# Denser interleaving of the dense expert's matmuls with the rank-count matmuls in the routing phase, with matching evacuation points on the vector engine

A Trainium2 kernel in raw Bass, reviewed for correctness before it was run.

## The reference

~~~python
import numpy as np
import jax
import jax.numpy as jnp
def _softmax(x, axis=-1):
    return jax.nn.softmax(x, axis=axis)
def _gelu(x):
    return jax.nn.gelu(x, approximate=True)
def _silu(x):
    return jax.nn.silu(x)
def _sigmoid(x):
    return jax.nn.sigmoid(x)
def _layernorm(x, axis=-1, eps=1e-05):
    m = jnp.mean(x, axis=axis, keepdims=True)
    v = jnp.var(x, axis=axis, keepdims=True)
    return (x - m) / jnp.sqrt(v + eps)
def _scatter_add(tgt, idx, src, axis=0):
    return tgt.at[idx].add(src)
def _segment_sum(src, seg, n):
    return jax.ops.segment_sum(src, seg, n)
kernel_name = 'mk_hybrid_d1_jaxref_r8_1b7d6d'
def setup_inputs(seed: int=0):
    np.random.seed(seed)
    _w = jnp.asarray
    def _L0_attn_a_setup():
        import jax, jax.numpy as jnp
        import numpy as np
        HIDDEN = 128
        N_HEAD = 16
        HEAD_DIM = HIDDEN // N_HEAD
        BATCH = 1
        SEQ = 512
        THETA = 10000.0
        def _rope_cos_sin(seq_len, head_dim, dtype=jnp.float32):
            inv_freq = 1.0 / THETA ** (jnp.arange(0, head_dim, 2, dtype=dtype) / head_dim)
            t = jnp.arange(seq_len, dtype=dtype)
            freqs = jnp.outer(t, inv_freq)
            return (jnp.cos(freqs), jnp.sin(freqs))
        def _apply_rope(x, cos, sin):
            x2 = x.reshape(*x.shape[:-1], -1, 2)
            x_re, x_im = (x2[..., 0], x2[..., 1])
            c = cos[None, :, None, :]
            s = sin[None, :, None, :]
            out_re = x_re * c - x_im * s
            out_im = x_re * s + x_im * c
            out = jnp.stack([out_re, out_im], axis=-1)
            return out.reshape(x.shape)
        key = jax.random.key(seed)
        kx, kq, kk, kv = jax.random.split(key, 4)
        scale = 1.0 / np.sqrt(HIDDEN)
        return {'x': jax.random.normal(kx, (BATCH, SEQ, HIDDEN), dtype=jnp.float32), 'wq': jax.random.normal(kq, (HIDDEN, HIDDEN), dtype=jnp.float32) * scale, 'wk': jax.random.normal(kk, (HIDDEN, HIDDEN), dtype=jnp.float32) * scale, 'wv': jax.random.normal(kv, (HIDDEN, HIDDEN), dtype=jnp.float32) * scale}
    _L0_attn_a_in = _L0_attn_a_setup()
    def _L0_attn_b_setup():
        import jax, jax.numpy as jnp
        import numpy as np
        D_MODEL = 128
        D_STATE = 128
        D_CONV = 4
        EXPAND = 2
        HEADDIM = 64
        CHUNK = 32
        D_INNER = EXPAND * D_MODEL
        NHEADS = D_INNER // HEADDIM
        CONV_DIM = D_INNER + 2 * D_STATE
        D_IN_PROJ = 2 * D_INNER + 2 * D_STATE + NHEADS
        EPS = 1e-05
        def rmsnorm(x, w, eps=EPS):
            return x * jax.lax.rsqrt(jnp.mean(x * x, axis=-1, keepdims=True) + eps) * w
        def _ssd(xd, a, Bm, Cm):
            b, l, h, p = xd.shape
            n = Bm.shape[-1]
            nc = l // CHUNK
            xd = xd.reshape(b, nc, CHUNK, h, p)
            a = a.reshape(b, nc, CHUNK, h).transpose(0, 3, 1, 2)
            Bm = Bm.reshape(b, nc, CHUNK, n)
            Cm = Cm.reshape(b, nc, CHUNK, n)
            a_cs = jnp.cumsum(a, axis=-1)
            diff = a_cs[..., :, None] - a_cs[..., None, :]
            mask = jnp.tril(jnp.ones((CHUNK, CHUNK), bool))
            Lm = jnp.exp(jnp.where(mask, diff, 0.0)) * mask
            Y_diag = jnp.einsum('bcln,bcsn,bhcls,bcshp->bclhp', Cm, Bm, Lm, xd)
            decay_states = jnp.exp(a_cs[..., -1:] - a_cs)
            states = jnp.einsum('bcln,bhcl,bclhp->bchpn', Bm, decay_states, xd)
            tot = jnp.pad(a_cs[..., -1], ((0, 0), (0, 0), (1, 0)))
            tot_cs = jnp.cumsum(tot, axis=-1)
            dchunk = tot_cs[..., :, None] - tot_cs[..., None, :]
            cmask = jnp.tril(jnp.ones((nc + 1, nc + 1), bool))
            dchunk = jnp.exp(jnp.where(cmask, dchunk, 0.0)) * cmask
            states = jnp.concatenate([jnp.zeros_like(states[:, :1]), states], axis=1)
            new_states = jnp.einsum('bhzc,bchpn->bzhpn', dchunk, states)
            init_states = new_states[:, :-1]
            Y_off = jnp.einsum('bcln,bchpn,bhcl->bclhp', Cm, init_states, jnp.exp(a_cs))
            return (Y_diag + Y_off).reshape(b, l, h, p)
        key = jax.random.key(seed)
        ks = jax.random.split(key, 8)
        B, L = (2, 256)
        def w(k, shape, sc=0.02):
            return jax.random.normal(k, shape, jnp.float32) * sc
        return {'x': jax.random.normal(ks[0], (B, L, D_MODEL), jnp.float32), 'norm_w': jnp.ones((D_MODEL,), jnp.float32), 'in_proj_w': w(ks[1], (D_IN_PROJ, D_MODEL)), 'conv_w': w(ks[2], (CONV_DIM, 1, D_CONV), 0.2), 'conv_b': jnp.zeros((CONV_DIM,), jnp.float32), 'dt_bias': w(ks[3], (NHEADS,), 1.0), 'A_log': jnp.log(1.0 + 15.0 * jax.random.uniform(ks[4], (NHEADS,), jnp.float32)), 'D': jnp.ones((NHEADS,), jnp.float32), 'gnorm_w': jnp.ones((D_INNER,), jnp.float32), 'out_proj_w': w(ks[5], (D_MODEL, D_INNER))}
    _L0_attn_b_in = _L0_attn_b_setup()
    def _L0_ffn_setup():
        import math
        import jax, jax.numpy as jnp
        import numpy as np
        D_MODEL = 128
        D_FF = 512
        N_EXPERTS = 8
        CAPACITY_FACTOR = 1.25
        L, B = (64, 8)
        def _route(tokens, router_w):
            T = tokens.shape[0]
            E = router_w.shape[0]
            capacity = int(math.ceil(T / E * CAPACITY_FACTOR))
            logits = tokens @ router_w.T
            probs = jax.nn.softmax(logits, axis=-1)
            top1_idx = jnp.argmax(probs, axis=-1)
            top1_prob = jnp.max(probs, axis=-1)
            order = jnp.lexsort((-top1_prob, top1_idx))
            sorted_e = top1_idx[order]
            counts = jnp.bincount(top1_idx, length=E)
            start = jnp.cumsum(counts) - counts
            pos_in_group = jnp.arange(T) - start[sorted_e]
            keep_sorted = pos_in_group < capacity
            keep = jnp.zeros((T,), bool).at[order].set(keep_sorted)
            return jnp.where(keep, top1_idx, 0).astype(jnp.int32)
        key = jax.random.key(seed)
        ks = jax.random.split(key, 6)
        s_in = 1.0 / math.sqrt(D_MODEL)
        s_ff = 1.0 / math.sqrt(D_FF)
        return {'x': jax.random.normal(ks[0], (L, B, D_MODEL), dtype=jnp.float32), 'router_w': jax.random.uniform(ks[1], (N_EXPERTS, D_MODEL), minval=-s_in, maxval=s_in), 'W1': jax.random.uniform(ks[2], (N_EXPERTS, D_MODEL, D_FF), minval=-s_in, maxval=s_in), 'b1': jax.random.uniform(ks[3], (N_EXPERTS, D_FF), minval=-s_in, maxval=s_in), 'W2': jax.random.uniform(ks[4], (N_EXPERTS, D_FF, D_MODEL), minval=-s_ff, maxval=s_ff), 'b2': jax.random.uniform(ks[5], (N_EXPERTS, D_MODEL), minval=-s_ff, maxval=s_ff)}
    _L0_ffn_in = _L0_ffn_setup()
    _d = {'L0_attn_a_x': _L0_attn_a_in['x'], 'L0_attn_a_wq': _L0_attn_a_in['wq'], 'L0_attn_a_wk': _L0_attn_a_in['wk'], 'L0_attn_a_wv': _L0_attn_a_in['wv'], 'L0_attn_b_norm_w': _L0_attn_b_in['norm_w'], 'L0_attn_b_in_proj_w': _L0_attn_b_in['in_proj_w'], 'L0_attn_b_conv_w': _L0_attn_b_in['conv_w'], 'L0_attn_b_conv_b': _L0_attn_b_in['conv_b'], 'L0_attn_b_dt_bias': _L0_attn_b_in['dt_bias'], 'L0_attn_b_A_log': _L0_attn_b_in['A_log'], 'L0_attn_b_D': _L0_attn_b_in['D'], 'L0_attn_b_gnorm_w': _L0_attn_b_in['gnorm_w'], 'L0_attn_b_out_proj_w': _L0_attn_b_in['out_proj_w'], 'L0_ffn_router_w': _L0_ffn_in['router_w'], 'L0_ffn_W1': _L0_ffn_in['W1'], 'L0_ffn_b1': _L0_ffn_in['b1'], 'L0_ffn_W2': _L0_ffn_in['W2'], 'L0_ffn_b2': _L0_ffn_in['b2']}
    _x0 = _d['L0_attn_a_x']
    _d['L0_attn_a_x'] = jax.random.normal(jax.random.fold_in(jax.random.key(seed), 1), (2, 1024, 128), dtype=_x0.dtype)
    del _x0
    return _d
def reference(L0_attn_a_x, L0_attn_a_wq, L0_attn_a_wk, L0_attn_a_wv, L0_attn_b_norm_w, L0_attn_b_in_proj_w, L0_attn_b_conv_w, L0_attn_b_conv_b, L0_attn_b_dt_bias, L0_attn_b_A_log, L0_attn_b_D, L0_attn_b_gnorm_w, L0_attn_b_out_proj_w, L0_ffn_router_w, L0_ffn_W1, L0_ffn_b1, L0_ffn_W2, L0_ffn_b2):
    def _L0_attn_a_ref(x, wq, wk, wv):
        import jax, jax.numpy as jnp
        import numpy as np
        HIDDEN = 128
        N_HEAD = 16
        HEAD_DIM = HIDDEN // N_HEAD
        BATCH = 1
        SEQ = 512
        THETA = 10000.0
        def _rope_cos_sin(seq_len, head_dim, dtype=jnp.float32):
            inv_freq = 1.0 / THETA ** (jnp.arange(0, head_dim, 2, dtype=dtype) / head_dim)
            t = jnp.arange(seq_len, dtype=dtype)
            freqs = jnp.outer(t, inv_freq)
            return (jnp.cos(freqs), jnp.sin(freqs))
        def _apply_rope(x, cos, sin):
            x2 = x.reshape(*x.shape[:-1], -1, 2)
            x_re, x_im = (x2[..., 0], x2[..., 1])
            c = cos[None, :, None, :]
            s = sin[None, :, None, :]
            out_re = x_re * c - x_im * s
            out_im = x_re * s + x_im * c
            out = jnp.stack([out_re, out_im], axis=-1)
            return out.reshape(x.shape)
        B, S, _ = x.shape
        xq = (x @ wq.T).reshape(B, S, N_HEAD, HEAD_DIM).astype(jnp.float32)
        xk = (x @ wk.T).reshape(B, S, N_HEAD, HEAD_DIM).astype(jnp.float32)
        xv = (x @ wv.T).reshape(B, S, N_HEAD, HEAD_DIM).astype(jnp.float32)
        cos, sin = _rope_cos_sin(S, HEAD_DIM)
        q = _apply_rope(xq, cos, sin)
        k = _apply_rope(xk, cos, sin)
        scores = jnp.einsum('bqhd,bkhd->bhqk', q, k) / jnp.sqrt(jnp.asarray(HEAD_DIM, dtype=q.dtype))
        attn = jax.nn.softmax(scores, axis=-1)
        out = jnp.einsum('bhqk,bkhd->bqhd', attn, xv)
        return out.reshape(B, S, N_HEAD * HEAD_DIM)
    def _L0_attn_b_ref(x, norm_w, in_proj_w, conv_w, conv_b, dt_bias, A_log, D, gnorm_w, out_proj_w):
        import jax, jax.numpy as jnp
        import numpy as np
        D_MODEL = 128
        D_STATE = 128
        D_CONV = 4
        EXPAND = 2
        HEADDIM = 64
        CHUNK = 32
        D_INNER = EXPAND * D_MODEL
        NHEADS = D_INNER // HEADDIM
        CONV_DIM = D_INNER + 2 * D_STATE
        D_IN_PROJ = 2 * D_INNER + 2 * D_STATE + NHEADS
        EPS = 1e-05
        def rmsnorm(x, w, eps=EPS):
            return x * jax.lax.rsqrt(jnp.mean(x * x, axis=-1, keepdims=True) + eps) * w
        def _ssd(xd, a, Bm, Cm):
            b, l, h, p = xd.shape
            n = Bm.shape[-1]
            nc = l // CHUNK
            xd = xd.reshape(b, nc, CHUNK, h, p)
            a = a.reshape(b, nc, CHUNK, h).transpose(0, 3, 1, 2)
            Bm = Bm.reshape(b, nc, CHUNK, n)
            Cm = Cm.reshape(b, nc, CHUNK, n)
            a_cs = jnp.cumsum(a, axis=-1)
            diff = a_cs[..., :, None] - a_cs[..., None, :]
            mask = jnp.tril(jnp.ones((CHUNK, CHUNK), bool))
            Lm = jnp.exp(jnp.where(mask, diff, 0.0)) * mask
            Y_diag = jnp.einsum('bcln,bcsn,bhcls,bcshp->bclhp', Cm, Bm, Lm, xd)
            decay_states = jnp.exp(a_cs[..., -1:] - a_cs)
            states = jnp.einsum('bcln,bhcl,bclhp->bchpn', Bm, decay_states, xd)
            tot = jnp.pad(a_cs[..., -1], ((0, 0), (0, 0), (1, 0)))
            tot_cs = jnp.cumsum(tot, axis=-1)
            dchunk = tot_cs[..., :, None] - tot_cs[..., None, :]
            cmask = jnp.tril(jnp.ones((nc + 1, nc + 1), bool))
            dchunk = jnp.exp(jnp.where(cmask, dchunk, 0.0)) * cmask
            states = jnp.concatenate([jnp.zeros_like(states[:, :1]), states], axis=1)
            new_states = jnp.einsum('bhzc,bchpn->bzhpn', dchunk, states)
            init_states = new_states[:, :-1]
            Y_off = jnp.einsum('bcln,bchpn,bhcl->bclhp', Cm, init_states, jnp.exp(a_cs))
            return (Y_diag + Y_off).reshape(b, l, h, p)
        res = x
        u = rmsnorm(x, norm_w)
        zxbcdt = u @ in_proj_w.T
        z, xBC, dt = jnp.split(zxbcdt, [D_INNER, D_INNER + CONV_DIM], axis=-1)
        xBC_t = jnp.pad(xBC.transpose(0, 2, 1), ((0, 0), (0, 0), (D_CONV - 1, 0)))
        conv = jax.lax.conv_general_dilated(xBC_t, conv_w, (1,), 'VALID', dimension_numbers=('NCH', 'OIH', 'NCH'), feature_group_count=CONV_DIM)
        xBC = jax.nn.silu(conv.transpose(0, 2, 1) + conv_b)
        xs, Bm, Cm = jnp.split(xBC, [D_INNER, D_INNER + D_STATE], axis=-1)
        dt = jax.nn.softplus(dt + dt_bias)
        A = -jnp.exp(A_log)
        xh = xs.reshape(xs.shape[0], xs.shape[1], NHEADS, HEADDIM)
        y = _ssd(xh * dt[..., None], dt * A, Bm, Cm)
        y = y + D[None, None, :, None] * xh
        y = y.reshape(xs.shape)
        y = rmsnorm(y * jax.nn.silu(z), gnorm_w)
        return res + y @ out_proj_w.T
    def _L0_ffn_ref(x, router_w, W1, b1, W2, b2):
        import math
        import jax, jax.numpy as jnp
        import numpy as np
        D_MODEL = 128
        D_FF = 512
        N_EXPERTS = 8
        CAPACITY_FACTOR = 1.25
        L, B = (64, 8)
        def _route(tokens, router_w):
            T = tokens.shape[0]
            E = router_w.shape[0]
            capacity = int(math.ceil(T / E * CAPACITY_FACTOR))
            logits = tokens @ router_w.T
            probs = jax.nn.softmax(logits, axis=-1)
            top1_idx = jnp.argmax(probs, axis=-1)
            top1_prob = jnp.max(probs, axis=-1)
            order = jnp.lexsort((-top1_prob, top1_idx))
            sorted_e = top1_idx[order]
            counts = jnp.bincount(top1_idx, length=E)
            start = jnp.cumsum(counts) - counts
            pos_in_group = jnp.arange(T) - start[sorted_e]
            keep_sorted = pos_in_group < capacity
            keep = jnp.zeros((T,), bool).at[order].set(keep_sorted)
            return jnp.where(keep, top1_idx, 0).astype(jnp.int32)
        Lx, Bx, D = x.shape
        T = Lx * Bx
        E = router_w.shape[0]
        tokens = x.reshape(T, D)
        final_e = _route(tokens, router_w)
        out = jnp.zeros_like(tokens)
        for e in range(E):
            h = jax.nn.relu(tokens @ W1[e] + b1[e])
            y = h @ W2[e] + b2[e]
            out = out + jnp.where((final_e == e)[:, None], y, 0.0)
        return out.reshape(Lx, Bx, D)
    x = L0_attn_a_x
    x = x + _L0_attn_a_ref(_layernorm(x, axis=-1), L0_attn_a_wq, L0_attn_a_wk, L0_attn_a_wv)
    x = x + _L0_ffn_ref(_layernorm(x, axis=-1), L0_ffn_router_w, L0_ffn_W1, L0_ffn_b1, L0_ffn_W2, L0_ffn_b2)
    x = x + _L0_attn_b_ref(_layernorm(x, axis=-1), L0_attn_b_norm_w, L0_attn_b_in_proj_w, L0_attn_b_conv_w, L0_attn_b_conv_b, L0_attn_b_dt_bias, L0_attn_b_A_log, L0_attn_b_D, L0_attn_b_gnorm_w, L0_attn_b_out_proj_w)
    x = x + _L0_ffn_ref(_layernorm(x, axis=-1), L0_ffn_router_w, L0_ffn_W1, L0_ffn_b1, L0_ffn_W2, L0_ffn_b2)
    return x
_drawn_inputs = setup_inputs
def setup_inputs(seed=0):
    import zlib
    import numpy as np
    out = dict(_drawn_inputs(seed))
    spreads = {'L0_attn_b_norm_w': (1.0, 0.2),
     'L0_attn_b_conv_b': (0.0, 0.1),
     'L0_attn_b_D': (1.0, 0.2),
     'L0_attn_b_gnorm_w': (1.0, 0.2)}
    factors = {'L0_attn_b_dt_bias': 6.076, 'L0_attn_b_A_log': 8.0}
    for name, (base, spread) in spreads.items():
        noise = np.random.default_rng([zlib.crc32(name.encode()), seed]).standard_normal(out[name].shape)
        drawn = base * np.exp(spread * noise) if base else spread * noise
        out[name] = jnp.asarray(drawn.astype(out[name].dtype))
    for name, factor in factors.items():
        out[name] = (out[name] * factor).astype(out[name].dtype)
    return out
~~~

## The kernel before

This version passed the check below.

Parts that the change does not touch are left out, as marked.

~~~python
from contextlib import ExitStack
import concourse.bass as bass
from concourse import mybir
F32 = mybir.dt.float32
BF16 = mybir.dt.bfloat16
U32 = mybir.dt.uint32
ALU = mybir.AluOpType
ACT = mybir.ActivationFunctionType
AX = mybir.AxisListType
P = 128
BATCH, SEQ, D = 2, 1024, 128
TOK = BATCH * SEQ
TILES = TOK // P
BT = SEQ // P
HEADS, HD = 16, 8
UNITS = BATCH * HEADS
EPS = 1e-5
EXPERTS, FF = 8, 512
FT = FF // P
CAP = 320
CT = 3
SLOTS = (EXPERTS - 1) * CAP
ROWS = SLOTS + TOK
ROW = D + 1
FILL = 112
QUAD = 32
EARLY = 3
STEPS = 4 * TILES
RANK_RING = 6
INNER, STATE, TAPS = 256, 128, 4
SHEADS, SW = 4, 64
XC = INNER // P
CONV = XC + 2
PROJ = 2 * INNER + 2 * STATE + SHEADS
LAST = P - 1
TINY = 1e-9
PARTS = 3
SROWS = PARTS * PARTS * HD
KROWS = 96
ATT_SCALE = float(HD) ** -0.5
FINISH = 5
ROWS_OUT = 9
RING = 4
LOADS = PARTS + 1
HALF = 512
VCOL = 32
UCOL = HD + 1
PAIRS = UNITS // 2
def bass_hybrid(nc, t, out, stage=9):
    ctx = ExitStack()
    with ctx:
        def sb(name, shape, dt=F32):
            return ctx.enter_context(nc.sbuf_tensor(name, shape, dt))
        def pb(name, shape, dt=F32):
            return ctx.enter_context(nc.psum_tensor(name, shape, dt))
        def sem(name):
            return ctx.enter_context(nc.semaphore(name))
        def dram(name, shape, dt=F32):
            return nc.dram_tensor(name, shape, dt, kind="Internal").ap()
# ... lines 60 to 112 left out
        def sb(name, shape, dt=F32):
            return scope.enter_context(nc.sbuf_tensor(name, shape, dt))
# ... lines 115 to 445 left out
        def _(pool):
# ... lines 447 to 497 left out
            def body(g, where):
                for j in range(4):
                    n = 4 * g + j
                    past(pool, s_pv, 4 * (4 * g + j - 1))
                    pool.tensor_tensor(vstage[:, j % 2, :, (j % 2) * UCOL:(j % 2) * UCOL + HD],
                                       values[:, bass.ds(4 * g + j, 1), :, :].rearrange("p u t d -> p (u t) d"),
                                       zeros[:, 0:BT * HD].rearrange("p (t d) -> p t d", t=BT), ALU.add).then_inc(s_vst, 1)
                    if j % 2 == 0 and (where > 0 or j > 0):
                        weigh(2 * g + j // 2 - 1)
                    if where < 2 or j < 2:
                        max_parts(n + 2, j)
                    if where == 2 and j == 2 and stage >= 1:
                        rsqrt(1, rstd, [0])
            groups(pool, body)
# ... lines 512 to 530 left out
            def state_space(k):
# ... lines 532 to 536 left out
                def segments(i):
                    T = chunk_tile(i)
# ... lines 539 to 545 left out
                for i in range(TILES + 3):
# ... lines 547 to 559 left out
                    if i >= 3:
                        T = chunk_tile(i - 3)
# ... lines 562 to 570 left out
        def _(dve):
# ... lines 572 to 604 left out
                dve.wait_ge(s_p2, n)
                dve.tensor_tensor(rope_a[:, n % RING, :], rope_b[:, n % RING, :], part(n, 1), ALU.subtract).then_inc(s_r2, 1)
            dve.wait_ge(s_const, 32)
            for n in range(1, 8 + 3):
                if n <= 8:
                    rope_products(n)
                if n >= 3:
                    second_rest(n - 2)
                if n == 3:
                    dve.memset(ka[:].bitcast(F32), 0.0).then_inc(s_init, 1)
            def maxima(n, j, tiles):
                past(dve, s_pl, 4 * (n - 1) - 2)
                for i in tiles:
                    dve.wait_ge(s_ms, BT * n + i + 1)
                    dve.tensor_reduce(negmax[:, j % 2, i:i + 1], mbank[:, i % 2, :], AX.X, ALU.max,
                                      negate=True).then_inc(s_mx, 1)
            def finish(p):
                dve.wait_ge(s_ot, p + 1)
                past(dve, s_at, p)
                for qh in range(2):
                    src = bank[7].rearrange("p (b e q c) -> p b q c e", b=4, e=2, q=2)[:, :, qh, 0:2 * UCOL, :]
                    dve.tensor_reduce(osum[:, qh * 4:(qh + 1) * 4, :], src, AX.X, ALU.add).then_inc(s_oa, 1)
                dve.wait_ge(s_oa, 2 * p + 2)
                dve.reciprocal(orec[:], osum[:].rearrange("p t (u c) -> p t u c", u=2)[:, :, :, HD]).then_inc(s_od, 1)
            def residual(b):
                tl = slice(b * BT, (b + 1) * BT)
                dve.wait_ge(s_at, HEADS // 2 * (b + 1))
                link(dve.tensor_tensor(x[:, tl, :].rearrange("p t (h d) -> p t h d", h=HEADS),
                                       x[:, tl, :].rearrange("p t (h d) -> p t h d", h=HEADS),
                                       att[:, b * HEADS:(b + 1) * HEADS, :, :].rearrange("p h t d -> p t h d"), ALU.add))
            maxima(0, 0, range(BT))
            maxima(1, 1, range(BT))
            def body(g, where):
                for j in range(4):
                    n = 4 * g + j
                    ahead = where < 2 or j < 2
                    if ahead:
                        maxima(n + 2, j, range(FINISH))
                    if j % 2 == 0 and (where > 0 or j > 0):
                        finish(2 * g + j // 2 - 1)
                    if where == 2 and j == 0:
                        residual(0)
                    if where == 2 and j == 1 and stage >= 1:
                        layernorm(0, 1)
                    if where == 2 and j == 2 and stage >= 1:
                        normalise(0, 1)
                    if ahead:
                        maxima(n + 2, j, range(FINISH, BT))
            groups(dve, body)
            finish(PAIRS - 1)
            residual(1)
            def experts(f, k):
                if f == 0:
                    layernorm(1, k)
                    normalise(1, k)
                else:
                    for b in range(BATCH):
                        layernorm(b, k)
                    for b in range(BATCH):
                        normalise(b, k)
                top, total_e, prob, left_of, rank, chosen, place, base, elsewhere = (r8[:, i, :] for i in range(9))
                wide = [P, TILES, EXPERTS]
                dve.wait_ge(s_rt, f + 1)
                logits = bank[4].rearrange("p (c q e) -> p q c e", c=4, q=4)[:, :, :, 0:EXPERTS]
                link(dve.tensor_reduce(top.rearrange("p (q c) -> p q c", q=4), logits, AX.X, ALU.max))
                link_to(dve.tensor_tensor(z_log[:].rearrange("p (q c) e -> p q c e", q=4), logits,
                                          top.rearrange("p (q c) -> p q c", q=4).unsqueeze(3).to_broadcast([P, 4, 4, EXPERTS]),
                                          ALU.subtract), s_zl, f + 1)
                if f == 0:
                    dve.wait_ge(s_moew, 16 * 6)
                leftb = left[:].unsqueeze(1).to_broadcast(wide)
                link(dve.scalar_tensor_tensor(w_log[:], z_log[:], 0.0, leftb, ALU.is_equal, ALU.mult))
                dve.wait_ge(s_el, f + 1)
                dve.tensor_reduce(left_of, w_log[:], AX.X, ALU.max)
                link(dve.tensor_reduce(total_e, e_log[:], AX.X, ALU.add))
                link(dve.reciprocal(prob, total_e))
                for c in range(4):
                    dve.tensor_tensor(diag[:, 4 * c:4 * c + 4, :], ident[:].unsqueeze(1).to_broadcast([P, 4, P]),
                                      prob[:, 4 * c:4 * c + 4].unsqueeze(2).to_broadcast([P, 4, P]), ALU.mult).then_inc(s_dg, 1)
                dve.tensor_tensor(onehot[:], leftb, left_of.unsqueeze(2).to_broadcast(wide), ALU.is_equal).then_inc(s_oh, 1)
                dve.tensor_scalar(elsewhere, left_of, float(EXPERTS), None, ALU.is_lt)
                link(dve.scalar_tensor_tensor(base, left_of, -float(CAP), own_row[:], ALU.mult, ALU.subtract))
                link(dve.tensor_scalar(base, base, float(SLOTS), None, ALU.add))
                if f == 0:
                    dve.tensor_scalar(xn[:, :, D], own_row[:], -float(SLOTS), None, ALU.add)
                def slots(g):
                    tl = slice(4 * g, 4 * g + 4)
                    dve.wait_ge(s_rk, STEPS * f + TILES * (g + 1))
                    link(dve.tensor_tensor(w_log[:, tl, :], bank[g][:, 0:4 * EXPERTS].rearrange("p (t e) -> p t e", t=4),
                                           onehot[:, tl, :], ALU.mult))
                    link(dve.tensor_reduce(rank[:, tl], w_log[:, tl, :], AX.X, ALU.add))
                    dve.scalar_tensor_tensor(chosen[:, tl], rank[:, tl], float(CAP), elsewhere[:, tl], ALU.is_lt, ALU.mult)
                    link(dve.tensor_tensor(place[:, tl], rank[:, tl], base[:, tl], ALU.add))
                    link(dve.tensor_tensor(place[:, tl], place[:, tl], chosen[:, tl], ALU.mult))
                    dve.tensor_tensor(slot[:, tl], place[:, tl], own_row[:, tl], ALU.add).then_inc(s_slot, 1)
                for n in range(STEPS):
                    g, j = n // TILES, n % TILES
                    if j == 0:
                        dve.wait_ge(s_pwc, 4 * f + g + 1)
                    past(dve, s_rk, STEPS * f + max(0, n - RANK_RING + 1))
                    pj = prob[:, j:j + 1]
                    columns = prow[:, g * HALF:(g + 1) * HALF]
                    if j // 4 == g:
                        own = (3 - j % 4) * P
                        ins = dve.scalar_tensor_tensor(before[:, n % RANK_RING, :], columns, pj, tri_tiny[:, own:own + HALF], ALU.subtract, ALU.is_lt)
                    else:
                        ins = dve.tensor_scalar(before[:, n % RANK_RING, :], columns, pj, None, ALU.is_lt if g < j // 4 else ALU.is_le)
                    ins.then_inc(s_bf, 1)
                    if g > 0 and j == 3:
                        slots(g - 1)
                    if n in (27, 51):
                        y_out(f, n // 51)
                slots(3)
                y_out(f, 2)
                y_out(f, 3)
                for e in range(1, EXPERTS):
                    sorted_out(f, e)
                    if e > 1:
                        for i in (1, 3):
                            hidden_out(f, e - 1, i)
                    if e > 2:
                        y_out(f, 3 + e - 2)
                for i in (1, 3):
                    hidden_out(f, EXPERTS - 1, i)
                y_out(f, 3 + EXPERTS - 2)
                y_out(f, 3 + EXPERTS - 1)
            def sorted_out(f, e):
                dve.wait_ge(s_st, (EXPERTS - 1) * f + e)
                dve.tensor_copy(sortedT[:, (e - 1) * CAP:e * CAP], bank[(4, 7)[e % 2]][:, 0:CAP]).then_inc(s_stc, 1)
                dve.wait_ge(s_srt[e], 32 * (f + 1))
                dve.tensor_copy(dest[:, e, 0:2], sorted_x[:, e, 0:2, D])
                dve.tensor_copy(dest[0:CAP - 2 * P, e, 2:3], sorted_x[0:CAP - 2 * P, e, 2, D:ROW]).then_inc(s_dest, 1)
            def add_experts(f, groups_of_tiles):
                for g in groups_of_tiles:
                    dve.wait_ge(s_ga[g], 16 * (f + 1))
                    ins = dve.tensor_tensor(x[:, 4 * g:4 * g + 4, :], x[:, 4 * g:4 * g + 4, :],
                                            gathered[:, 4 * g:4 * g + 4, :], ALU.add)
                link(ins)
            def link_to(ins, semaphore, value):
                ins.then_inc(semaphore, 1)
                dve.wait_ge(semaphore, value)
            def hidden_out(f, e, i):
                h = hs(f, e, i)
                dve.wait_ge(s_h, h + 1)
                dve.wait_ge(s_y, ys(f, 3) if e == 1 else ys(f, 3 + e - 2) + 1)
                dve.tensor_scalar(hidden[:, e % 2, i, 0:CAP], bank[i][:, 0:CAP], b1T[:, e * FT + i:e * FT + i + 1], 0.0,
                                  ALU.add, ALU.max).then_inc(s_hv, 1)
            def y_out(f, i):
                yi = ys(f, i)
                dve.wait_ge(s_y, yi + 1)
                if yi >= 2:
                    dve.wait_ge(*after_store[yi - 2])
                if i < 4:
                    dve.tensor_tensor(y_sb[:, yi % 2, :, :], bank[6].rearrange("p (m d) -> p m d", m=4),
                                      b2[:, 0, :].unsqueeze(1).to_broadcast([P, 4, D]), ALU.add).then_inc(s_yc, 1)
                else:
                    e = i - 3
                    src = bank[5 + e % 2].rearrange("p (m d) -> p m d", m=4)
                    dve.tensor_tensor(y_sb[:, yi % 2, 0:2, :], src[:, 0:2, :],
                                      b2[:, e, :].unsqueeze(1).to_broadcast([P, 2, D]), ALU.add)
                    dve.tensor_tensor(y_sb[0:CAP - 2 * P, yi % 2, 2, :], src[0:CAP - 2 * P, 2, :],
                                      b2[0:CAP - 2 * P, e, :], ALU.add).then_inc(s_yc, 1)
            def softplus():
                v, e, z, z2, p, q = (sp_tmp[:, i, :] for i in range(6))
                by_head = "p (t h) -> p t h"
                dve.wait_ge(m_dt, 1)
                link(dve.tensor_tensor(v.rearrange("p (q c h) -> p q c h", q=4, c=4),
                                       bank[4].rearrange("p (c q h) -> p q c h", c=4, q=4)[:, :, :, 0:SHEADS],
                                       dt_bias[:].unsqueeze(1).unsqueeze(1).to_broadcast([P, 4, 4, SHEADS]), ALU.add))
                dve.scalar_tensor_tensor(q, v, -1.0, v, ALU.mult, ALU.min).then_inc(m_dt, 1)
                dve.wait_ge(m_de, 1)
                link(dve.tensor_scalar(z2, e, 2.0, None, ALU.add))
                link(dve.reciprocal(p, z2))
                link(dve.tensor_tensor(z, e, p, ALU.mult))
                link(dve.tensor_tensor(z2, z, z, ALU.mult))
                link(dve.tensor_scalar(p, z2, 1.0 / 17, None, ALU.mult))
                for n in range(15, 1, -2):
                    link(dve.scalar_tensor_tensor(p, p, 1.0 / n, z2, ALU.add, ALU.mult))
                link(dve.scalar_tensor_tensor(q, p, 1.0, z, ALU.add, ALU.mult))
                link(dve.tensor_scalar(q, q, 2.0, None, ALU.mult))
                link(dve.scalar_tensor_tensor(dt[:].rearrange("p t h -> p (t h)"), v, 0.0, q, ALU.max, ALU.add))
                dve.tensor_tensor(log_decay[:], dt[:], neg_a[:].unsqueeze(1).to_broadcast([P, TILES, SHEADS]),
                                  ALU.mult).then_inc(m_dec, 1)
            def state_space(k):
                for b in range(BATCH):
                    add_experts(0, [2 * b, 2 * b + 1])
                    layernorm(b, k)
                for b in range(BATCH):
                    tl = slice(b * BT, (b + 1) * BT)
                    dve.wait_ge(s_rstd, 2 * k + b + 1)
                    link(dve.tensor_tensor(rms[:, tl], meanvar[:, tl, 1], rstd[:, tl], ALU.mult))
                    link(dve.tensor_tensor(rms[:, tl], rms[:, tl], rstd[:, tl], ALU.mult))
                    dve.tensor_scalar(rms[:, tl], rms[:, tl], EPS, None, ALU.add).then_inc(s_ln, 1)
                for b in range(BATCH):
                    for i in range(b * BT, (b + 1) * BT):
                        ins = dve.tensor_scalar(xn[:, i, 0:D], x[:, i, :], meanvar[:, i, 0:1], rstd[:, i:i + 1],
                                                ALU.subtract, ALU.mult)
                    ins.then_inc(m_xn, 1)
                dve.wait_ge(s_nega, 1)
                link(dve.tensor_scalar(neg_a[:], neg_a[:], -1.0, None, ALU.mult))
                softplus()
                def convolve(u):
                    h, b, c = convolved(u)
                    dve.wait_ge(m_tap, u + 1)
                    for w in range(1, TAPS):
                        ins = dve.scalar_tensor_tensor(conv_out(u), before_conv[:, c, b, h * HALF + w:h * HALF + w + HALF],
                                                       conv_w[:, c, w:w + 1], conv_out(u), ALU.mult, ALU.add)
                        if w < TAPS - 1:
                            link(ins)
                    ins.then_inc(m_conv, 1)
                for u in range(CONV * BATCH):
                    convolve(u)
                def chunk_a(i):
                    T, r = chunk_tile(i), i % 2
                    wide = [P, SHEADS, P]
                    thin = [P, SHEADS, SW]
                    dve.wait_ge(m_g, i + 1)
                    dve.tensor_tensor(cb[:, r, :], bank[1][:, 0:P], upto[:], ALU.mult).then_inc(m_gm, 1)
                    dve.wait_ge(m_B, i + 1)
                    past(dve, m_y, i - 1)
                    past(dve, m_xdd, i - 1)
                    dve.tensor_tensor(xd[:, r, :, :], bank[0][:, 0:INNER].rearrange("p (h w) -> p h w", h=SHEADS),
# ... lines 827 to 857 left out
                def chunk_c(i):
                    T = chunk_tile(i)
# ... lines 860 to 862 left out
                def chunk_d(i):
                    T = chunk_tile(i)
# ... lines 865 to 894 left out
        def _(act):
# ... lines 896 to 922 left out
            def body(g, where):
                for j in range(4):
                    n = 4 * g + j
                    for i in range(16):
# ... lines 927 to 929 left out
                        act.activation(probs[:, (i // 2) % 4, (i % 2) * HALF:(i % 2 + 1) * HALF], bank[4 + i % 2],
                                       ACT.Exp, scale=ATT_SCALE).then_inc(s_pr, 1)
                        if i == 2 and j % 2 == 0 and (where > 0 or j > 0):
                            o_copy(2 * g + j // 2 - 1)
                        if i == ROWS_OUT and (where < 2 or j < 3):
                            rows_out(n + 1, j + 1)
            def rows_out(n, j):
# ... lines 937 to 950 left out
            def experts(f, k):
# ... lines 952 to 960 left out
                for i in range(16):
                    g = i // FT
                    if i == EARLY:
                        for c in range(4):
                            act.wait_ge(s_pw, 4 * f + c + 1)
                            act.activation(prow[:, c * HALF:(c + 1) * HALF], bank[c], ACT.Copy).then_inc(s_pwc, 1)
                    if g >= 2 and i % FT == 0:
                        act.wait_ge(s_y, ys(f, g - 2) + 1)
                    relu(f, 0, i, HALF, bank[(5, 7)[i % 2]], hidden[:, g % 2, i % FT, :])
# ... lines 970 to 1061 left out
        def _(pe):
# ... lines 1063 to 1110 left out
            def scores(n, slot, i):
                if i == 0:
                    pe.wait_ge(s_mrow, 16 * PARTS * (n + 1))
                past(pe, s_pr, 16 * n + i - 1)
                pe.matmul(bank[4 + i % 2], ka[0:KROWS + PARTS, slot, (i // 2) * P:(i // 2 + 1) * P],
                          qa[0:KROWS + PARTS, slot, (i % 2) * HALF:(i % 2 + 1) * HALF], start=True, stop=True).then_inc(s_sc, 1)
            def values_product(n, vslot, k, p=0):
                if k == 0:
                    pe.wait_ge(s_vst, n + 1)
                    if vslot == 0:
                        past(pe, s_oc, p)
                pe.wait_ge(s_pr, 16 * n + 4 * k + 4)
                for e in range(2):
                    for h in range(2):
                        q = VCOL * (2 * e + h)
                        ins = pe.matmul(bank[6][q:q + VCOL, :], vstage[:, vslot, 2 * k + e, :],
                                        probs[:, (2 * k + e) % 4, h * HALF:(h + 1) * HALF],
                                        start=(k == 0 and vslot == 0), stop=(k == 3 and vslot == 1))
                ins.then_inc(s_pv, 1)
            def out_transpose(p, maxima_out):
                pe.wait_ge(s_oc, p + 1)
                past(pe, s_oa, 2 * p)
                pe.wait_ge(s_mc, maxima_out)
                for k in range(4):
                    ins = pe.transpose(bank[7][:, k * P:(k + 1) * P], o_sb[:, k * P:(k + 1) * P], ident[:])
                ins.then_inc(s_ot, 1)
            for i in range(BT):
                max_scores(0, 0, i, 0)
            max_transpose(0, 0)
            for i in range(BT):
                max_scores(1, 1, i, 0)
            def body(g, where):
                for j in range(4):
                    n = 4 * g + j
                    ahead = where < 2 or j < 2
                    turn = g + (j + 2) // 4
                    for k in range(4):
                        scores(n, j, 4 * k)
                        scores(n, j, 4 * k + 1)
                        if k > 0:
                            values_product(n, j % 2, k - 1, 2 * g + j // 2)
                        elif where > 0 or j > 0:
                            values_product(n - 1, (j + 1) % 2, 3)
                        scores(n, j, 4 * k + 2)
                        scores(n, j, 4 * k + 3)
                        if ahead:
                            max_scores(n + 2, (j + 2) % 4, 2 * k, turn)
                            max_scores(n + 2, (j + 2) % 4, 2 * k + 1, turn)
                        if k == 1 and (where < 2 or j < 3):
                            max_transpose(n + 1, 2 * g + (j - 1) // 2)
                        if k == 2 and j % 2 == 0 and (where > 0 or j > 0):
                            out_transpose(2 * g + j // 2 - 1, n + 2)
            pe.wait_ge(s_ones, 1)
            groups(pe, body)
            values_product(UNITS - 1, 1, 3)
            out_transpose(PAIRS - 1, UNITS)
            def experts(f, k):
                if f == 0:
                    pe.wait_ge(s_moew, 16 * 6)
                    pe.transpose(bank[5][:, 0:EXPERTS], router[:], ident[0:EXPERTS, 0:EXPERTS])
                    pe.transpose(bank[5][:, P:P + EXPERTS * FT], b1rows[:], ident[0:EXPERTS * FT, 0:EXPERTS * FT]).then_inc(s_wt, 1)
                transpose_tiles(k, xn)
                pe.wait_ge(s_wtc, 3)
                for q in range(4):
                    pe.wait_ge(s_trc, 4 * k + q + 1)
                    ins = pe.matmul(bank[4][q * QUAD:(q + 1) * QUAD, :], routerT[:], xnT[:, q * HALF:(q + 1) * HALF],
                                    start=True, stop=True)
                ins.then_inc(s_lt, 1)
                pe.wait_ge(s_lc, f + 1)
                for c in range(4):
                    ins = pe.transpose(bank[4][:, c * P:(c + 1) * P], prow[:, c * P:(c + 1) * P], ident[:])
                ins.then_inc(s_rt, 1)
                pe.wait_ge(s_ew, 32 * EXPERTS)
                def dense_hidden(i):
                    h = hs(f, 0, i)
                    if i >= 2:
                        pe.wait_ge(s_ha, acts(f) + i - 1)
                    pe.matmul(bank[(5, 7)[i % 2]], w1[:, 0, (i % FT) * P:(i % FT + 1) * P],
                              xnT[:, (i // FT) * HALF:(i // FT + 1) * HALF], start=True, stop=True).then_inc(s_h, 1)
                def dense_out(i):
                    g = i // 4
                    pe.wait_ge(s_ha, acts(f) + 4 * g + 4)
                    if i % 4 == 0:
                        past(pe, s_yc, ys(f, g))
                    for c in range(FT):
                        ins = pe.matmul(bank[6][:, (i % 4) * D:(i % 4 + 1) * D],
                                        hidden[:, g % 2, c, (i % 4) * P:(i % 4 + 1) * P], w2[:, 0, c, :],
                                        start=(c == 0), stop=(c == FT - 1))
                    if i % 4 == 3:
                        ins.then_inc(s_y, 1)
                dense = ([(dense_hidden, i) for i in range(2 * FT)] + [(dense_out, i) for i in range(4)] +
                         [(dense_hidden, i) for i in range(2 * FT, 3 * FT)] + [(dense_out, i) for i in range(4, 8)] +
                         [(dense_hidden, i) for i in range(3 * FT, 4 * FT)] + [(dense_out, i) for i in range(8, 16)])
                for step, i in dense[:EARLY]:
                    step(i)
                for c in range(4):
                    pe.wait_ge(s_dg, 4 * f + c + 1)
                    pe.matmul(bank[c], ones[:], diag[:, 4 * c:4 * c + 4, :].rearrange("p t n -> p (t n)"),
                              start=True, stop=True).then_inc(s_pw, 1)
                pe.wait_ge(s_oh, f + 1)
                for n in range(STEPS):
                    g, j = n // TILES, n % TILES
                    if j == 0:
                        pe.wait_ge(s_pwc, 4 * f + g + 1)
                    pe.wait_ge(s_bf, STEPS * f + n + 1)
                    for i in range(4):
                        ins = pe.matmul(bank[g][:, i * EXPERTS:(i + 1) * EXPERTS], before[:, n % RANK_RING, i * P:(i + 1) * P],
                                        onehot[:, j, :], start=(j == 0 and i == 0), stop=(j == TILES - 1),
                                        skip_group_check=True)
                    ins.then_inc(s_rk, 1)
                    if n % 3 == 3 - 1 and EARLY + n // 3 < 32:
                        step, i = dense[EARLY + n // 3]
                        step(i)
                for step, i in dense[EARLY + STEPS // 3:]:
                    step(i)
                def sorted_in(e):
                    pe.wait_ge(s_srt[e], 32 * (f + 1))
                    if e == 1:
                        pe.wait_ge(s_ha, acts(f) + 16)
                    elif e > 2:
                        pe.wait_ge(s_stc, (EXPERTS - 1) * f + e - 2)
                    for m in range(CT):
                        n = min(P, CAP - m * P)
                        ins = pe.transpose(bank[(4, 7)[e % 2]][:, m * P:m * P + n], sorted_x[0:n, e, m, 0:D], ident[0:n, 0:n])
                    ins.then_inc(s_st, 1)
                def sparse_hidden(e):
                    pe.wait_ge(s_stc, (EXPERTS - 1) * f + e)
                    if e == 1:
                        pe.wait_ge(s_slot, 4 * f + 4)
                    for i in range(FT):
                        if e > 1:
                            if i % 2 == 0:
                                pe.wait_ge(s_ha, acts(f) + 16 + 2 * (e - 2) + i // 2 + 1)
                            else:
                                pe.wait_ge(s_hv, 2 * (EXPERTS - 1) * f + 2 * (e - 2) + i // 2 + 1)
                        pe.matmul(bank[i][:, 0:CAP], w1[:, e, i * P:(i + 1) * P], sortedT[:, (e - 1) * CAP:e * CAP],
                                  start=True, stop=True).then_inc(s_h, 1)
                def sparse_out(e):
                    pe.wait_ge(s_ha, acts(f) + 16 + 2 * e)
                    pe.wait_ge(s_hv, 2 * (EXPERTS - 1) * f + 2 * e)
                    pe.wait_ge(s_yc, ys(f, 3 + e - 2) + 1 if e > 1 else ys(f, 3) + 1)
                    for m in range(CT):
                        n = min(P, CAP - m * P)
                        for c in range(FT):
                            ins = pe.matmul(bank[5 + e % 2][0:n, m * D:(m + 1) * D], hidden[:, e % 2, c, m * P:m * P + n],
                                            w2[:, e, c, :], start=(c == 0), stop=(c == FT - 1))
                    ins.then_inc(s_y, 1)
                sorted_in(1)
                sorted_in(2)
                sparse_hidden(1)
                for e in range(1, EXPERTS):
                    if e < EXPERTS - 1:
                        sparse_hidden(e + 1)
                    if e < EXPERTS - 2:
                        sorted_in(e + 2)
                    sparse_out(e)
            def state_space(kt):
                pe.wait_ge(m_w, 16 * 15)
                for c in range(6):
                    ins = pe.transpose(bank[c // 4][:, (c % 4) * P:(c % 4 + 1) * P], win_rows[:, c, :], ident[:])
                    if c == 3:
                        ins.then_inc(m_wt, 1)
                pe.transpose(bank[1][:, 2 * P:2 * P + SHEADS], wdt_rows[:], ident[0:SHEADS, 0:SHEADS]).then_inc(m_wt, 1)
                for c in range(XC):
                    ins = pe.transpose(bank[2][:, c * P:(c + 1) * P], wout_rows[:, c * P:(c + 1) * P], ident[:])
                ins.then_inc(m_wt, 1)
                transpose_tiles(kt, un)
                pe.wait_ge(m_wc, 5)
                for q in range(4):
                    pe.wait_ge(s_trc, 4 * kt + q + 1)
                    ins = pe.matmul(bank[4][q * QUAD:(q + 1) * QUAD, :], wdtT[:], xnT[:, q * HALF:(q + 1) * HALF],
                                    start=True, stop=True)
                ins.then_inc(m_lt, 1)
                def project(n):
                    h, b, j = projections[n]
                    c = XC + j if j < CONV else j - CONV
                    past(pe, m_zc, n - 3 if n < early else n)
                    pe.matmul(bank[n % 4] if n < early else bank[3], winT[:, c * P:(c + 1) * P],
                              xnT[:, b * SEQ + h * HALF:b * SEQ + (h + 1) * HALF], start=True, stop=True).then_inc(m_zx, 1)
                for n in range(2):
                    project(n)
                pe.wait_ge(m_lc, 1)
                for c in range(4):
                    ins = pe.transpose(bank[4][:, c * P:(c + 1) * P], dtT[:, c * P:(c + 1) * P], ident[:])
                ins.then_inc(m_dt, 1)
                for n in range(2, early):
                    project(n)
                pe.wait_ge(m_dec, 1)
                decays = log_decay[:].rearrange("p t h -> p (t h)")
                pe.matmul(bank[7][:, 0:TILES * SHEADS], upto[:], decays, start=True, stop=True)
                pe.matmul(bank[7][:, TILES * SHEADS:2 * TILES * SHEADS], ones[:], decays, start=True, stop=True).then_inc(m_bc, 1)
                pe.wait_ge(m_zc, early)
                def chunk_a(i):
                    T, b, c = chunk_tile(i), i % 2, i // 2
                    cols = slice(T * P, (T + 1) * P)
                    past(pe, m_xd, i)
                    past(pe, m_B, i)
                    pe.wait_ge(m_xbc, CONV * (b + 1) if c < BT // 2 else CONV * (BATCH + b + 1))
                    for ct in range(XC + 1):
                        ins = pe.transpose(bank[0][:, ct * P:(ct + 1) * P], xbc[:, ct, cols], ident[:])
                    ins.then_inc(m_tp, 1)
                    pe.wait_ge(m_ua, i + 1)
                    past(pe, m_L, i)
                    for h in range(SHEADS):
                        ins = pe.matmul(bank[2][:, h * P:(h + 1) * P], seg[:, i % 2, h, :], upto[:], start=True, stop=True)
                    ins.then_inc(m_df, 1)
                    past(pe, m_gm, i)
                    past(pe, m_yb, i - 2)
                    pe.matmul(bank[1][:, 0:P], xbc[:, XC, cols], xbc[:, XC + 1, cols], start=True, stop=True).then_inc(m_g, 1)
                def before_chunk(i):
                    T, b, c = chunk_tile(i), i % 2, i // 2
                    cols = slice(T * P, (T + 1) * P)
                    if c > 0:
                        pe.wait_ge(m_gm, i + 1)
                        pe.wait_ge(m_st, i - 1)
                        pe.matmul(bank[1][:, P:P + INNER], xbc[:, XC + 1, cols],
                                  state[:, b, c % 2, :, :].rearrange("p h w -> p (h w)"), start=True, stop=True).then_inc(m_yo, 1)
                def chunk_b(i):
                    r, b, c = i % 2, i % 2, i // 2
                    pe.wait_ge(m_M, i + 1)
                    pe.wait_ge(m_xd, i + 1)
                    past(pe, m_u, i)
                    for h in range(SHEADS):
                        dst = bank[4][(h % 2) * SW:(h % 2 + 1) * SW, (h // 2) * P:(h // 2 + 1) * P]
# ... lines 1335 to 1374 left out
def shape_constants():
# ... lines 1376 to 1386 left out
    c["left"] = np.tile(EXPERTS - np.arange(EXPERTS, dtype=np.float32), (P, 1))
# ... lines 1388 to 1396 left out
_INS = ['L0_attn_a_x', 'L0_attn_a_wq', 'L0_attn_a_wk', 'L0_attn_a_wv', 'L0_attn_b_norm_w', 'L0_attn_b_in_proj_w',
# ... lines 1398 to 1400 left out
def kernel(**inputs):
# ... lines 1402 to 1407 left out
    for name, a in [(n, inputs[n]) for n in _INS] + list(shape_constants().items()):
        a = _np.ascontiguousarray(a)
        arrays[f"in_{name}_dram"] = a
        tensors[name] = nc.dram_tensor(f"in_{name}_dram", a.shape, _mybir.dt.from_np(a.dtype), kind="ExternalInput").ap()
    out = nc.dram_tensor("out_0_dram", (BATCH, SEQ, D), _mybir.dt.float32, kind="ExternalOutput").ap()
# ... lines 1413 to 1416 left out
~~~

## The change

While the routing phase counts ranks, the tensor engine has spare time between the small `before` × `onehot` matmuls. The change puts one step of expert 0's dense FFN after every second rank step instead of every third, so that all the dense steps after the first `EARLY` run inside the 64-step rank loop and none is left for a tail. The vector engine's evacuations of the first two dense output groups move earlier, from steps 27 and 51 to steps 19 and 35, to follow the new positions of their matmuls.

~~~diff
--- before.py
+++ after.py
@@ -711,10 +711,10 @@
                         ins = dve.tensor_scalar(before[:, n % RANK_RING, :], columns, pj, None, ALU.is_lt if g < j // 4 else ALU.is_le)
                     ins.then_inc(s_bf, 1)
                     if g > 0 and j == 3:
                         slots(g - 1)
-                    if n in (27, 51):
-                        y_out(f, n // 51)
+                    if n in (19, 35):
+                        y_out(f, n // 35)
                 slots(3)
                 y_out(f, 2)
                 y_out(f, 3)
                 for e in range(1, EXPERTS):
@@ -1217,12 +1217,12 @@
                         ins = pe.matmul(bank[g][:, i * EXPERTS:(i + 1) * EXPERTS], before[:, n % RANK_RING, i * P:(i + 1) * P],
                                         onehot[:, j, :], start=(j == 0 and i == 0), stop=(j == TILES - 1),
                                         skip_group_check=True)
                     ins.then_inc(s_rk, 1)
-                    if n % 3 == 3 - 1 and EARLY + n // 3 < 32:
-                        step, i = dense[EARLY + n // 3]
+                    if n % 2 == 2 - 1 and EARLY + n // 2 < 32:
+                        step, i = dense[EARLY + n // 2]
                         step(i)
-                for step, i in dense[EARLY + STEPS // 3:]:
+                for step, i in dense[EARLY + STEPS // 2:]:
                     step(i)
                 def sorted_in(e):
                     pe.wait_ge(s_srt[e], 32 * (f + 1))
                     if e == 1:
~~~

## The check

The check is the build for the chip, then a run in the instruction-level simulator with its race detector on. The run must end, and the outputs must be finite and agree with the reference within bounds. The ways it can end:

A. it passes
B. a data race: two accesses to the same memory (SBUF, PSUM or DRAM) that nothing orders, a PSUM bank conflict among them
C. a semaphore race: a wait that different increments can meet, or an increment or clear that is not ordered with a wait and can change what the wait sees
D. deadlock or hang: instructions wait on each other for ever, whether the build finds the cycle, the simulator stops, or the run times out
E. NaN or inf turns up in an output or on the way
F. wrong values: finite, but they differ from the reference by more than the check allows
G. a read of memory that was never written or still holds another tile's data, or an access out of bounds
H. the build refuses the kernel: no space, an operand or instruction that the hardware rules do not allow, or a check of the builder such as low-precision accumulation
I. the chip stops the program with an error

## The review, before the run

Only `experts` changes, on two engines. Data, shapes and arithmetic stay the same, so the risk lies in the order of waits between PE and DVE.

**Step coverage.** `dense` has 8+4+4+4+4+8 = 32 entries, and `EARLY` = 3 run before the loop. Odd n gives n//2 = 0..31, and the guard `EARLY + n // 2 < 32` keeps 0..28. Entries 3..31 therefore run at n = 1, 3, …, 57, and `dense[35:]` is empty. Every step runs exactly once, so the totals of `s_h` and `s_y` are unchanged.

**New positions on PE** (entry k runs at n = 2(k−3)+1):
- `dense_out` 0..3 are entries 8..11; the `s_y` increment comes at n = 17.
- `dense_hidden` 8..11 are entries 12..15, n = 19..25.
- `dense_out` 4..7 are entries 16..19, n = 27..33.
- `dense_hidden` 12..15 are entries 20..23, n = 35..41.
- `dense_out` 8..11 are entries 24..27, n = 43..49.
- `dense_out` 12..15 are entries 28..31, n = 51..57.

**First two evacuations.** DVE runs `y_out(f, 0)` after producing step 19, and its `s_y` arrives at PE step 17. `y_out(f, 1)` follows step 35, and its `s_y` arrives at PE step 33. PE needs only `before` steps that are already produced, so both are safe.

**ACT.** Relu 8 waits for `s_y` of group 0 (n = 17), and relu 12 for group 1 (n = 33). Their hidden matmuls come at n = 19 and n = 35. `dense_hidden` waits on `s_ha` only for relus whose inputs were issued earlier. These are safe.

**Bank 6, the least trusted place.** PE writes it in `dense_out` and DVE reads it in `y_out`. Reuse is guarded by `if i % 4 == 0: past(pe, s_yc, ys(f, g))`, which waits until the previous group is evacuated; the other uses of `past` fit "wait for at least this value, unless it is zero".
- Group 1, n = 27: needs `y_out(f, 0)`, which DVE does after step 19. Safe.
- Group 2, n = 43: needs `y_out(f, 1)`, after step 35. Safe.
- Group 3, n = 51: needs `y_out(f, 2)`. DVE issues that only after its whole 64-step loop and after `slots(3)`.

**Can DVE reach `y_out(f, 2)` while PE stands at n = 51?** PE has finished the rank matmuls of steps 0..51, so `s_rk` = 64f + 52. DVE's ring guard is `past(dve, s_rk, STEPS * f + max(0, n - RANK_RING + 1))` with `RANK_RING` = 6. Step 57 needs 52 and passes. Step 58 needs 53, and that increment belongs to PE step 52, which is queued behind the blocked `dense_out(12)`.

DVE therefore stops at step 58 and never gets to `slots(3)`, which itself needs `s_rk` = 64f + 64, nor to `y_out(f, 2)`. PE waits for `s_yc` and DVE waits for `s_rk`. In the code shown only `y_out` increments `s_yc`, so no third party releases either. Both instruction streams are in order.

The earlier version avoided this cycle. Its 21 interleaved steps ended at entry 23, so outputs 8..15 ran after the last rank matmul, when DVE was free to finish its loop and evacuate group 2. The new rate moves groups 2 and 3 into the loop, but DVE gained no third evacuation point there.

**Other suspicions.**
- The rank accumulations in banks 0..3 and the dense work in banks 5, 6 and 7 stay on separate banks.
- `hidden[:, g % 2]` reuse is still guarded by `s_y`.
- `y_sb` reuse is still guarded by `after_store`.
- No new operand shapes, reads or dtypes appear.

The stop comes in the first call of `experts` (f = 0), before any output is written.

A 3%, B 1%, C 1%, D 93%, E 0.5%, F 0.5%, G 0.5%, H 0.5%, I 0%.
Forecast: D.

## The result

The version deadlocked.

~~~text
DeadlockException: Deadlock detected!
simulate(): machine quiescent with 53 timeline(s) still parked — deadlock:
  core 0 I-1857: parked on SemWait { wait: SyncWait { sync_type: semaphore, id: 162, ant_name: Some("s_rk"), wait_mode: sem_ge_imm, wait_value: Some(53), wait_reg: None }, receive_overhead_ns: 7 }
  core 0 I-1859: parked on DeviceAcquire { device: Engine { engine: DVE, component: WAIT_STAGE }, role: OTHER, parts: DeviceParts { mask: 65535, mode: 0 } }
  core 0 I-1861: parked on DeviceAcquire { device: Engine { engine: DVE, component: WAIT_STAGE }, role: OTHER, parts: DeviceParts { mask: 65535, mode: 0 } }
  core 0 I-1863: parked on DeviceAcquire { device: Engine { engine: DVE, component: WAIT_STAGE }, role: OTHER, parts: DeviceParts { mask: 65535, mode: 0 } }
  core 0 I-1865: parked on DeviceAcquire { device: Engine { engine: DVE, component: WAIT_STAGE }, role: OTHER, parts: DeviceParts { mask: 65535, mode: 0 } }
  core 0 I-1867: parked on DeviceAcquire { device: Engine { engine: DVE, component: WAIT_STAGE }, role: OTHER, parts: DeviceParts { mask: 65535, mode: 0 } }
  core 0 I-1869: parked on DeviceAcquire { device: Engine { engine: DVE, component: WAIT_STAGE }, role: OTHER, parts: DeviceParts { mask: 65535, mode: 0 } }
  core 0 I-1871: parked on DeviceAcquire { device: Engine { engine: DVE, component: WAIT_STAGE }, role: OTHER, parts: DeviceParts { mask: 65535, mode: 0 } }
  core 0 I-1873: parked on DeviceAcquire { device: Engine { engine: DVE, component: WAIT_STAGE }, role: OTHER, parts: DeviceParts { mask: 65535, mode: 0 } }
  core 0 I-310: parked on SemWait { wait: SyncWait { sync_type: semaphore, id: 164, ant_name: Some("s_scat"), wait_mode: sem_ge_imm, wait_value: Some(256), wait_reg: None }, receive_overhead_ns: 0 }
  core 0 I-3815: parked on SemWait { wait: SyncWait { sync_type: semaphore, id: 176, ant_name: Some("s_h"), wait_mode: sem_ge_imm, wait_value: Some(17), wait_reg: None }, receive_overhead_ns: 8 }
  core 0 I-3817: parked on DeviceAcquire { device: Engine { engine: Activation, component: WAIT_STAGE }, role: OTHER, parts: DeviceParts { mask: 65535, mode: 0 } }
  core 0 I-6027: parked on DeviceAcquire { device: Engine { engine: PE, component: WAIT_STAGE }, role: OTHER, parts: DeviceParts { mask: 65535, mode: 0 } }
  core 0 I-6027: parked on SemWait { wait: SyncWait { sync_type: semaphore, id: 180, ant_na
~~~

## The repair

A later version passed the same check. Against the failing version:

~~~diff
--- before.py
+++ after.py
@@ -19,18 +19,19 @@
 FT = FF // P
 CAP = 320
 CT = 3
 SLOTS = (EXPERTS - 1) * CAP
 ROWS = SLOTS + TOK
 ROW = D + 1
 FILL = 112
 QUAD = 32
 EARLY = 3
+OUT_STEPS = (29, 53)
 STEPS = 4 * TILES
 RANK_RING = 6
 INNER, STATE, TAPS = 256, 128, 4
 SHEADS, SW = 4, 64
 XC = INNER // P
 CONV = XC + 2
 PROJ = 2 * INNER + 2 * STATE + SHEADS
 LAST = P - 1
 TINY = 1e-9
@@ -706,20 +707,20 @@
                     columns = prow[:, g * HALF:(g + 1) * HALF]
                     if j // 4 == g:
                         own = (3 - j % 4) * P
                         ins = dve.scalar_tensor_tensor(before[:, n % RANK_RING, :], columns, pj, tri_tiny[:, own:own + HALF], ALU.subtract, ALU.is_lt)
                     else:
                         ins = dve.tensor_scalar(before[:, n % RANK_RING, :], columns, pj, None, ALU.is_lt if g < j // 4 else ALU.is_le)
                     ins.then_inc(s_bf, 1)
                     if g > 0 and j == 3:
                         slots(g - 1)
-                    if n in (19, 35):
-                        y_out(f, n // 35)
+                    if n in OUT_STEPS:
+                        y_out(f, OUT_STEPS.index(n))
                 slots(3)
                 y_out(f, 2)
                 y_out(f, 3)
                 for e in range(1, EXPERTS):
                     sorted_out(f, e)
                     if e > 1:
                         for i in (1, 3):
                             hidden_out(f, e - 1, i)
                     if e > 2:
@@ -1212,22 +1213,22 @@
                     g, j = n // TILES, n % TILES
                     if j == 0:
                         pe.wait_ge(s_pwc, 4 * f + g + 1)
                     pe.wait_ge(s_bf, STEPS * f + n + 1)
                     for i in range(4):
                         ins = pe.matmul(bank[g][:, i * EXPERTS:(i + 1) * EXPERTS], before[:, n % RANK_RING, i * P:(i + 1) * P],
                                         onehot[:, j, :], start=(j == 0 and i == 0), stop=(j == TILES - 1),
                                         skip_group_check=True)
                     ins.then_inc(s_rk, 1)
-                    if n % 2 == 2 - 1 and EARLY + n // 2 < 32:
-                        step, i = dense[EARLY + n // 2]
+                    if n % 3 == 2:
+                        step, i = dense[EARLY + n // 3]
                         step(i)
-                for step, i in dense[EARLY + STEPS // 2:]:
+                for step, i in dense[EARLY + STEPS // 3:]:
                     step(i)
                 def sorted_in(e):
                     pe.wait_ge(s_srt[e], 32 * (f + 1))
                     if e == 1:
                         pe.wait_ge(s_ha, acts(f) + 16)
                     elif e > 2:
                         pe.wait_ge(s_stc, (EXPERTS - 1) * f + e - 2)
                     for m in range(CT):
                         n = min(P, CAP - m * P)
~~~

## Which parts matter

Each of these was run through the same check:

- only the part of the repair at lines 28 to 28 (from `STEPS = 4 * TILES`) of the failing version: deadlocked, as before
- only the part of the repair at lines 1221 to 1224 (from `if n % 2 == 2 - 1 and EARLY + n // 2 < 32:`) of the failing version: deadlocked, as before
- the repair without its part at lines 715 to 716 (from `if n in (19, 35):`) of the failing version: deadlocked, as before
- the repair without its part at lines 1221 to 1224 (from `if n % 2 == 2 - 1 and EARLY + n // 2 < 32:`) of the failing version: deadlocked, as before

## Why

**The fault.** Two pieces interact. On the tensor engine, `if n % 2 == 2 - 1 and EARLY + n // 2 < 32:` now runs all the remaining dense steps inside the rank loop. On the vector engine, only two evacuations stay in the loop (`if n in (19, 35):`). `y_out(f, 2)` still stands after the loop and after `slots(3)`.

**Tensor engine, in code order.** Entry k of `dense` runs at n = 2(k − 3) + 1. Entry 28 is `dense_out(12)`, so it runs at n = 51. By then the rank matmuls of steps 0 to 51 have raised `s_rk` to 52. `dense_out(12)` opens group 3 in bank 6, so it executes `past(pe, s_yc, ys(f, g))` with g = 3. That needs the evacuation of group 2. The rank matmuls of step 52 come after it in the same stream.

**Vector engine, in code order.** Steps 0 to 63 come first, then `slots(3)`, then `y_out(f, 2)`. The ring guard `max(0, n - RANK_RING + 1)` asks for 52 at step 57, which is met. At step 58 it asks for 53. Only tensor step 52 supplies the 53rd increment.

So the tensor engine waits for `s_yc`, which the vector engine would raise later in its stream. The vector engine waits for `s_rk`, which the tensor engine would raise later in its own.

**The message.** The vector engine is parked on `s_rk` with `wait_value: Some(53)`, which is step 58 with f = 0. The name in the tensor engine's wait is cut off, but it can be inferred. The vector engine has produced steps 0 to 57, so `s_bf` does not hold tensor step 52. ACT waits for `s_h` at 17, while the sixteen dense hidden matmuls were all issued by n = 41. ACT has therefore moved on from the dense relus, and `s_ha` does not hold `dense_out(12)`. `s_yc` is left.

**The repair.** It restores one dense step per three rank steps and moves the evacuations to 29 and 53. Entry k then runs at n = 3(k − 3) + 2, and entry 23 is the last one inside the loop, at n = 62. Entries 24 to 31, `dense_out(8)` to `dense_out(15)`, run after the last rank matmul. `s_rk` then reaches 64, the vector engine can finish its loop and `slots(3)`, and group 2 is evacuated. This removes the cycle itself.

**Both parts are needed together, as the runs show.**
- Rate three with evacuations at 19 and 35 deadlocked. Group 0's `s_y` then comes at tensor step 26, but the vector engine stops after step 19 and never makes step 20.
- Rate two with evacuations at 29 and 53 deadlocked. By the same count, `dense_out(8)` at n = 43 waits for the evacuation after vector step 53, while `s_rk` of 44 lets the vector engine pass step 49 and holds it at step 50.
- The `OUT_STEPS` line alone deadlocked; by itself it only defines a name.

Dropping the `< 32` guard has no effect, since the index never exceeds 23. The numbers 29 and 53 are not special: the version before the change passed with 27 and 51 at rate three.

**Not settled.** The messages of the partial runs are not printed, so their stopping points above are counted from the code. The engine that waits on `s_scat` is not identified. A repair at rate two that keeps every remaining dense step in the rank loop and group 3 in bank 6 could add a third evacuation inside the vector loop, for instance after step 51, since group 2's `s_y` comes at n = 49. This was not run, and `after_store`, which `y_out` also waits on, is left out above.

## On a chip

Yes: both waits are in the kernel's own instruction streams and neither can be met, so a chip would hang until the execution timeout. This rests on the code and on the Trainium skill's page "Debugging Trainium Hangs", which names an unsatisfiable set of semaphore waits as a cause of kernel hangs; it was not run on a chip.

## The review in hindsight

The review was right about both the letter and the mechanism. After clearing groups 1 and 2 it did not stop at the two evacuation points that the change had moved. It took the third reuse of bank 6 and asked, "Can DVE reach `y_out(f, 2)` while PE stands at n = 51?"

Putting the ring depth into numbers showed where the vector engine stops (the wait in `slots(3)` for 64, which the review also named, would have held it in any case): "Step 57 needs 52 and passes. Step 58 needs 53". The tool reported the same 53 on `s_rk`. The value also confirms f = 0, as the review said.

It explained as well why the earlier rate was safe: interleaving ended at entry 23, and outputs 8 to 15 ran after the last rank matmul. The repair returns to that arrangement.

## What to carry to other kernels

When work is interleaved more densely into a producer-consumer loop, list every step that has moved inside the loop and every semaphore it waits on, then find where in the other engine's stream that semaphore is raised. If the raise comes after the other engine's loop, check whether the ring depth, and every other wait before the raise, lets that engine get there; if not, the two stop each other. Treat the interleaving rate and the evacuation positions as one setting: the runs show that restoring the rate alone, or moving the positions alone, still deadlocks.
